# A change to a kernel

A Trainium2 kernel in raw Bass. Each change is traced through the code before it is run; then its result is given, and at the end why.

## The kernel

This version passes the check below. Parts that the changes do not touch are left out, as marked.

~~~python
from contextlib import ExitStack
import numpy as np
import concourse.bass as bass
from concourse import mybir
F32 = mybir.dt.float32
I32 = mybir.dt.int32
U32 = mybir.dt.uint32
BF16 = mybir.dt.bfloat16
ALU = mybir.AluOpType
ACT = mybir.ActivationFunctionType
X = mybir.AxisListType.X
P = 128
K = 4
R = 8
BATCH = 7
TM = 256
EPS = 1e-5
NO_NODE = 1 << 20
APART = 1 << 21
RSQRT_SEED = 0x5F3759DF
def tiles_of(n_nodes):
    tiles = -(-n_nodes // P)
    return -(-tiles // BATCH) * BATCH
def groups_of(n_edges):
    groups = -(-n_edges // (P * K))
    return -(-groups // R) * R
def row(t, i):
    return t[:, bass.ds(i, 1), :].rearrange("p o c -> p (o c)")
def col(t, i):
    return t[:, bass.ds(i, 1)]
class Steps:
    def __init__(self, engine, semaphore):
        self.engine, self.semaphore, self.n = engine, semaphore, 0
    def __call__(self, instruction):
        self.n += 1
        instruction.then_inc(self.semaphore, 1)
        self.engine.wait_ge(self.semaphore, self.n)
    def restart(self):
        self.engine.sem_clear(self.semaphore)
        self.n = 0
def build(nc, n_nodes, x, edges, dst_line, dst_next, gnn_W, gnn_b, ln1_g, ln1_b, Wx, bx, Wq, Wk, Wv, Wo, bo,
          ln2_g, ln2_b, W1, b1, W2, b2, Wg, bg, EW1, Eb1, EW2, Eb2, out):
    T = x.shape[0] // P
    NP = T * P
    C = x.shape[1]
    CC = C // P
    NG = edges.shape[0]
    F = W1.shape[1]
    FC = F // P
    DH, KR = Wq.shape
    H = C // DH
    QK = H * KR
    NX = EW1.shape[0]
    CAP = NP + TM
    MT = (2 * NP + NX * (TM - 1)) // TM
    MT += MT % 2
    HALVES = TM // P
    NI = -(-NP // TM)
    GP = NG // R
    NB = T // BATCH
    LAST = n_nodes - (T - 1) * P
    PAD_TILES = [t for t in range(T) if n_nodes - t * P < P]
    table = nc.dram_tensor("xn_table", [NP, C], F32, kind="Internal").ap()
    regions = nc.dram_tensor("expert_rows", [NX * CAP + TM, C + 1], F32, kind="Internal").ap()
    answers = nc.dram_tensor("expert_answers", [2 * NP, C], F32, kind="Internal").ap()
    ctx = ExitStack()
    with ctx:
        def sb(name, shape, dt=F32, scope=ctx):
            return scope.enter_context(nc.sbuf_tensor(name, shape, dt))
        def sem(name):
            return ctx.enter_context(nc.semaphore(name))
# ... lines 72 to 83 left out
        eb2_t = sb("eb2_t", [P, 2, C], scope=late)
        xrow = sb("xrow", [P, 2, HALVES, C + 1], scope=late)
        xcol = sb("xcol", [P, CC, TM], scope=late)
        hid = sb("hid", [P, FC, TM], scope=late)
# ... lines 88 to 98 left out
        first = sb("first", [R, GP], scope=scan)
        scan.close()
        G = sb("G", [P, R, K, C + 1], scope=early)
# ... lines 102 to 119 left out
        before = sb("before", [P, P], BF16, scope=early)
# ... lines 121 to 141 left out
        ek = sb("ek", [P, 2, QK], scope=setup)
# ... lines 143 to 202 left out
        bank = [ctx.enter_context(nc.psum_tensor(f"bank{i}", [P, 512], F32)) for i in range(8)]
# ... lines 204 to 218 left out
        S = {n: sem(n) for n in names}
        x_in = [sem(f"x_in{b}") for b in range(NB)]
        edge_in = [sem(f"edge_in{r}") for r in range(R)]
        gathered = [sem(f"gathered{r}") for r in range(R)]
        hidden = [sem(f"hidden{i}") for i in range(FC // 2)]
        gelued = [sem(f"gelued{i}") for i in range(FC // 2)]
        expert_in = [sem(f"expert_in{j}") for j in range(2)]
        expert_out = [sem(f"expert_out{j}") for j in range(2)]
        back_in = [sem(f"back_in{b}") for b in range(2)]
        N_WEIGHTS = 17
        block = ctx.enter_context(nc.Block())
        @block.sync
        def _(sp):
# ... lines 232 to 237 left out
            sp.dma_start(first_i[:], edges[:, 0:1, K:K + 1].rearrange("(r g) a b -> r (g a b)", r=R),
                         allow_slow_non_contiguous=True).then_inc(S["edges_scanned"], 16)
            for tile, src in ((wx, Wx), (wo, Wo), (gw, gnn_W), (w1, W1), (w2, W2), (wg, Wg)):
                sp.dma_start(tile[:], src.rearrange("(c p) n -> p c n", p=P)).then_inc(S["weights_loaded"], 16)
            for n, src in enumerate((ln1_g, ln1_b, ln2_g, ln2_b, bx)):
                sp.dma_start(lncol[:, n, :], src.rearrange("(c p) -> p c", p=P),
                             allow_slow_non_contiguous=True).then_inc(S["weights_loaded"], 16)
            sp.dma_start(b1c[:], b1.rearrange("(c p) -> p c", p=P), allow_slow_non_contiguous=True).then_inc(S["weights_loaded"], 16)
            sp.dma_start(b2r[:], b2.partition_broadcast(P)).then_inc(S["weights_loaded"], 16)
            sp.dma_start(gbr[:], gnn_b.partition_broadcast(P)).then_inc(S["weights_loaded"], 16)
            sp.dma_start(bgr[:], bg.partition_broadcast(P)).then_inc(S["weights_loaded"], 16)
            sp.dma_start(attend[QK:QK + 1, :], bo.partition_broadcast(1)).then_inc(S["weights_loaded"], 16)
            sp.dma_start(eb1[:].rearrange("p (e c) -> p e c", e=NX), Eb1.rearrange("e (c p) -> p e c", p=P),
                         allow_slow_non_contiguous=True).then_inc(S["weights_loaded"], 16)
            sp.wait_ge(S["heads_zeroed"], 1)
            for h in range(H):
                at, cc = h * DH % P, h * DH // P
                for start, width, src in ((KR * h, KR, Wq), (QK + KR * h, KR, Wk), (2 * QK + DH * h, DH, Wv)):
                    sp.dma_start(heads[at:at + DH, cc, start:start + width], src).then_inc(S["blocks_loaded"], 16)
            for b in range(NB):
                sp.wait_ge(S["xn_done"], BATCH * (b + 1))
                sp.dma_start(table[b * BATCH * P:(b + 1) * BATCH * P, :].rearrange("(t p) c -> p t c", p=P),
                             xn[:, b * BATCH:(b + 1) * BATCH, :]).then_inc(S["table_stored"], 16)
            sp.wait_ge(S["bounds_done"], 1)
            laps = sp.value_load(bounds[0:1, T + 2:T + 3], min_val=1, max_val=T)
            with sp.Fori(0, laps) as lap:
                with sp.Fori(0, NG // R) as b:
                    for r in range(R):
                        sp.wait_ge(S["groups_free"], lap * NG + b * R + (r + 1))
                        sp.dma_start(edge[:, r, :], edges[bass.ds(b * R + r, 1), :, :]
                                     .rearrange("o p k -> (o p) k")).then_inc(edge_in[r], 16)
            def load_expert(i, j):
                expert = sp.value_load(route_i[0:1, bass.ds(i, 1)], min_val=0, max_val=NX - 1)
                start = sp.value_load(route_i[0:1, bass.ds(i + MT, 1)], min_val=0, max_val=NX * CAP)
                sp.dma_start(xrow[:, j, :, :], regions[bass.ds(start, TM), :]
                             .rearrange("(h p) c -> p h c", p=P)).then_inc(expert_in[j], 16)
                sp.dma_start(ew1[:, j, :, :], EW1[bass.ds(expert, 1), :, :]
                             .rearrange("o (c p) f -> p (o c) f", p=P)).then_inc(expert_in[j], 16)
                sp.dma_start(ew2[:, j, :, :], EW2[bass.ds(expert, 1), :, :]
                             .rearrange("o (c p) f -> p (o c) f", p=P)).then_inc(expert_in[j], 16)
                sp.dma_start(eb1_t[:, j, :], eb1[:, bass.ds(expert * FC, FC)]).then_inc(expert_in[j], 16)
                sp.dma_start(eb2_t[:, j, :], Eb2[bass.ds(expert, 1), :].rearrange("o c -> (o c)")
                             .partition_broadcast(P)).then_inc(expert_in[j], 16)
            sp.wait_ge(S["tables_done"], 1)
            for e in range(NX):
                start = sp.value_load(route_i[0:1, 2 * MT + e:2 * MT + e + 1], min_val=0, max_val=NX * CAP)
                for h in range(HALVES):
                    sp.dma_start(regions[bass.ds(start + h * P, P), :], filler[:]).then_inc(S["filled"], 16)
            for h in range(HALVES):
                sp.dma_start(regions[NX * CAP + h * P:NX * CAP + (h + 1) * P, :], filler[:]).then_inc(S["filled"], 16)
            sp.wait_ge(S["filled"], 16 * HALVES * (NX + 1))
            sp.wait_ge(S["scattered"], 32 * T)
            for j in range(2):
                load_expert(j, j)
            with sp.Fori(1, MT // 2) as pair:
                for j in range(2):
                    sp.wait_ge(S["answer_done"], pair * 2 + (j - 1))
                    load_expert(pair * 2 + j, j)
            for j in range(2):
                sp.wait_ge(expert_out[j], 16 * HALVES * (MT // 2))
            for b in range(NB):
                if b >= 2:
                    sp.wait_ge(S["out_done"], 2 * BATCH * (b - 1))
                for k in range(2):
                    at = k * NP + b * BATCH * P
                    sp.dma_start(back[:, b % 2, k, :, :], answers[at:at + BATCH * P, :]
                                 .rearrange("(t p) c -> p t c", p=P)).then_inc(back_in[b % 2], 16)
        @block.gpsimd
        def _(pool):
# ... lines 307 to 320 left out
            def scatter(s):
                pool.wait_ge(S["places_done"], s + 1)
                pool.sem_inc(S["scatters_begun"], 1)
                for k in range(2):
                    pool.indirect_dma_start(out=regions[:, :],
                                            out_offset=bass.IndirectOffsetOnAxis(ap=place_i[:, k:k + 1], axis=0),
                                            in_=sent[:, k, :], in_offset=None).then_inc(S["scattered"], 16)
            pool.wait_ge(S["bounds_done"], 1)
            nc.gpsimd.memset(G[:, :, :, C:C + 1], 1.0).then_inc(S["ring_has_ones"], 1)
            laps = pool.value_load(bounds[0:1, T + 2:T + 3], min_val=1, max_val=T)
            next_tile = pool.alloc_register("next_tile")
            its_end = pool.alloc_register("its_end")
            pool.reg_mov(next_tile, 0)
            pool.reg_load(its_end, bounds[0:1, 2:3])
            pool.wait_ge(S["table_stored"], 16 * NB)
            with pool.Fori(0, laps * (NG // R)) as b:
                for r in range(R):
                    pool.wait_ge(edge_in[r], (b + 1) * 16)
                    pool.sem_inc(S["gathers_begun"], 1)
                    for k in range(K):
                        pool.indirect_dma_start(
                            out=G[:, r, k, 0:C], out_offset=None, in_=table[:, :],
                            in_offset=bass.IndirectOffsetOnAxis(ap=edge[:, r, k:k + 1], axis=0)
                        ).then_inc(gathered[r], 16)
                    pool.wait_ge(gathered[(r - 1) % R], (b + (1 if r else 0)) * (16 * K))
                    pool.sem_inc(S["groups_ready"], 1)
                with pool.While(lambda: pool.snap(its_end) < (b + 1) * R - 1):
                    scatter(pool.snap(next_tile, min_val=0, max_val=T - 1))
                    pool.reg_add(next_tile, next_tile, 1)
                    pool.reg_load(its_end, bounds[0:1, bass.ds(pool.snap(next_tile, min_val=0, max_val=T - 1) + 2, 1)])
            pool.wait_ge(gathered[R - 1], laps * (NG // R) * (16 * K))
            pool.sem_inc(S["groups_ready"], 1)
            with pool.Fori(pool.snap(next_tile, min_val=0, max_val=T - 1), T) as s:
                scatter(s)
            with pool.Fori(0, MT // 2) as pair:
                for j in range(2):
                    pool.wait_ge(S["answer_done"], pair * 2 + (j + 1))
                    pool.sem_inc(S["answers_begun"], 1)
                    for h in range(HALVES):
                        pool.indirect_dma_start(out=answers[:, :],
                                                out_offset=bass.IndirectOffsetOnAxis(ap=home[:, j, h:h + 1], axis=0),
                                                in_=ans[:, j, h, :], in_offset=None,
                                                bounds_check=2 * NP - 1, oob_is_err=False
                                                ).then_inc(expert_out[j], 16)
        @block.vector
        def _(dve):
            v = nc.vector
            step = Steps(dve, S["steps_dve"])
            def rsqrt(y, var, width):
                ve, t = nw[:, 0, 0:width], nw[:, 1, 0:width]
                step(v.tensor_scalar(ve, var, EPS, None, ALU.add))
                step(v.tensor_scalar(t.bitcast(I32), ve.bitcast(I32), 1, None, ALU.logical_shift_right))
                step(v.tensor_scalar(y.bitcast(I32), t.bitcast(I32), -1.0, float(RSQRT_SEED), ALU.mult, ALU.add))
                for _ in range(3):
                    step(v.tensor_tensor(t, y, y, ALU.mult))
                    step(v.scalar_tensor_tensor(t, t, -0.5, ve, ALU.mult, ALU.mult))
                    step(v.scalar_tensor_tensor(y, t, 1.5, y, ALU.add, ALU.mult))
            def spread(src, tiles):
                for i, t in enumerate(tiles):
                    ins = v.bn_stats(stats7[:, i, :], row(src, t))
                step(ins)
                for i in range(BATCH):
                    ins = v.bn_aggr(mvb[:, i, :], stats7[:, i, :])
                step(ins)
                rsqrt(rsb[:], mvb[:, :, 1], BATCH)
            def bc(ap, shape):
                return ap.to_broadcast(shape)
            for b in range(NB):
                dve.wait_ge(x_in[b], 16)
                spread(acc, [b * BATCH + i for i in range(BATCH)])
# ... lines 391 to 413 left out
            step(v.tensor_reduce(wrong[:], dline[:], X, ALU.add))
            step(v.tensor_copy(first[:], first_i[:]))
            step(v.tensor_tensor(below[:], bc(first[:].unsqueeze(1), [R, T, GP]),
                                 bc(tend[0:R, :].unsqueeze(2), [R, T, GP]), ALU.is_lt))
            step(v.tensor_reduce(nbelow[:], below[:], X, ALU.add))
# ... lines 419 to 422 left out
            step(v.tensor_scalar(gl[:, 0, :], bank[0][:, 0:T], -1.0, 0.0, ALU.add, ALU.max))
            step(v.tensor_scalar(gl[:, 0, T - 1:T], gl[:, 0, T - 1:T], float(NG - 1), None, ALU.max))
            step(v.tensor_scalar(fsum[:], bank[1][:, 0:1], 1.0, None, ALU.min))
            step(v.tensor_scalar(gl[:, 1, :], tbase[:, 0, :], float(NG) / P, float(NG - 1), ALU.mult, ALU.add))
            step(v.tensor_tensor(gl[:, 1, :], gl[:, 1, :], gl[:, 0, :], ALU.subtract))
            step(v.scalar_tensor_tensor(gl[:, 0, :], gl[:, 1, :], fsum[:], gl[:, 0, :], ALU.mult, ALU.add))
# ... lines 429 to 445 left out
            step(ins)
            dve.sem_inc(S["fold_copied"], 1)
            dve.wait_ge(S["constants_folded"], 1)
            for c in range(CC):
                v.tensor_scalar(w1[:, c, :], w1[:, c, :], lncol[:, 2, c:c + 1], None, ALU.mult)
            step(v.tensor_copy(fconst[:], bank[4][:, 0:2 * QK + C]))
            step(v.tensor_tensor(b1f[:], bank[5][:, 0:FC], b1c[:], ALU.add))
            with dve.Fori(0, NB) as b:
                step.restart()
                spread(xn, [b * BATCH + i for i in range(BATCH)])
                step(v.tensor_copy(mv[:, bass.ds(b * BATCH, BATCH), :], mvb[:]))
                step(v.tensor_copy(rs[:, bass.ds(b * BATCH, BATCH)], rsb[:]))
                for i in range(BATCH):
                    t = b * BATCH + i
                    dve.wait_ge(S["z_transposed"], b * BATCH + (i if i == 0 else i - 1))
                    v.tensor_scalar(z[:, i % 2, 0:C], row(xn, t), mvb[:, i, 0:1], rsb[:, i:i + 1],
                                    ALU.subtract, ALU.mult).then_inc(S["z_done"], 1)
                dve.wait_ge(S["logits_done"], (b + 1) * BATCH)
                v.tensor_tensor(logit[:, bass.ds(b * BATCH, BATCH), :],
                                bank[6][:, 0:BATCH * 2 * QK].rearrange("p (t c) -> p t c", t=BATCH),
                                bc(fconst[:, 0:2 * QK].unsqueeze(1), [P, BATCH, 2 * QK]),
                                ALU.add).then_inc(S["logits_taken"], 1)
            dve.wait_ge(S["logits_taken"], NB)
            for t in PAD_TILES:
                if n_nodes > t * P:
                    step(v.tensor_scalar(logit[:, t, QK:], logit[:, t, QK:], padneg[:], None, ALU.add))
                else:
                    step(v.tensor_scalar(logit[:, t, QK:], logit[:, t, QK:], -1e30, None, ALU.add))
            q = logit[:, :, 0:QK].rearrange("p t (h r) -> p t h r", r=KR)
# ... lines 475 to 487 left out
            step(v.tensor_reduce(red, q, X, ALU.add))
            step(v.reciprocal(qred[:], qred[:]))
            step(v.tensor_tensor(q, q, redb, ALU.mult))
            with dve.Fori(0, NB) as b:
                for i in range(BATCH):
                    t = b * BATCH + i
                    dve.wait_ge(S["kz_done"], b * BATCH + (i if i == 0 else i - 1))
                    v.tensor_scalar(z[:, i % 2, 0:C], row(xn, t), row(mv, t)[:, 0:1], col(rs, t),
                                    ALU.subtract, ALU.mult).then_inc(S["z_done"], 1)
            dve.wait_ge(S["kz_done"], T)
            step(v.tensor_copy(kz[:, 0:C + 1], bank[7][0:QK, 0:C + 1]))
            step(v.reciprocal(kz[:, C + 1:C + 2], kz[:, C:C + 1]))
            v.tensor_scalar(kz[:, 0:C], kz[:, 0:C], kz[:, C + 1:C + 2], None, ALU.mult).then_inc(S["kz_scaled"], 1)
            dve.wait_ge(S["kz_transposed"], 1)
            v.tensor_copy(kzT[:].rearrange("p c q -> p (c q)"), bank[0][:, 0:CC * QK]).then_inc(S["kzT_copied"], 1)
            dve.wait_ge(S["kv_done"], 1)
# ... lines 504 to 509 left out
            def visit(t, u, nodes):
                dve.wait_ge(S["groups_ready"], u + 2)
                for pair in range(K // 2):
                    dve.wait_ge(S["onehot_used"], (u + t) * 2 + (pair + 1))
                    for k in (2 * pair, 2 * pair + 1):
                        ins = v.tensor_scalar(onehot[:, k, :], nodes, row(edge, u % R)[:, K + k:K + k + 1], None,
                                              ALU.is_equal)
                    ins.then_inc(S["onehot_done"], 1)
            def attention(t, tp1):
                v.tensor_copy(q_t[:], row(logit, t)[:, 0:QK]).then_inc(S["q_staged"], 1)
                step(v.tensor_scalar(node[:, 0, :], lane[:], tbase[:, 0, :][:, bass.ds(t, 1)], None, ALU.add))
                step(v.tensor_scalar(node[:, 1, :], lane[:], tbase[:, 1, :][:, bass.ds(t, 1)], None, ALU.add))
                dve.wait_ge(S["fx_done"], tp1)
                step(v.tensor_tensor(fx[:], bank[2][:, 0:C], row(xn, t), ALU.add))
                step(v.bn_stats(stats[:], fx[:]))
                step(v.bn_aggr(mv1[:], stats[:]))
                rsqrt(rs1[:], mv1[:, 1:2], 1)
                v.tensor_scalar(z2[:], fx[:], mv1[:, 0:1], rs1[:], ALU.subtract, ALU.mult).then_inc(S["z2_done"], 1)
                step(v.tensor_tensor(part[:], row(acc, t), fx[:], ALU.add))
                step(v.tensor_tensor(part[:], part[:], b2r[:], ALU.add))
            def edges_of(t):
                lo = dve.value_load(bounds[0:1, bass.ds(t, 1)], min_val=0, max_val=T * NG)
                hi = dve.value_load(bounds[0:1, bass.ds(t + 1, 1)], min_val=0, max_val=T * NG)
                visit(t, lo, node[:, 1, :])
                with dve.If(lo < hi):
                    with dve.Fori(lo + 1, hi + 1) as u:
                        visit(t, u, node[:, 0, :])
                dve.wait_ge(S["onehot_used"], (hi + t) * 2 + 4)
            def mean(t):
                sums = bank[0]
                step(v.tensor_scalar(deg[:, 0:1], sums[:, C:C + 1], 1.0, None, ALU.max))
                step(v.reciprocal(deg[:, 1:2], deg[:, 0:1]))
                v.tensor_scalar(agg[:], sums[:, 0:C], deg[:, 1:2], None, ALU.mult).then_inc(S["agg_done"], 1)
                step(v.tensor_tensor(deg[:, 2:3], sums[:, C:C + 1], deg[:, 1:2], ALU.mult))
                step(v.scalar_tensor_tensor(part[:], gbr[:], deg[:, 2:3], part[:], ALU.mult, ALU.add))
            def route(s, sp1):
                step(v.bn_stats(stats[:], row(acc, s)))
                step(v.bn_aggr(mv1[:], stats[:]))
                rsqrt(rs1[:], mv1[:, 1:2], 1)
                dve.wait_ge(S["scattered"], s * 32)
                v.tensor_scalar(sent[:, 0, 0:C], row(acc, s), mv1[:, 0:1], rs1[:], ALU.subtract,
                                ALU.mult).then_inc(S["z3_done"], 1)
                step(v.tensor_scalar(sent[:, 1, 0:C], row(acc, s), mv1[:, 0:1], rs1[:], ALU.subtract, ALU.mult))
                step(v.tensor_scalar(sent[:, 0, C:C + 1], col(tok, s), 0.0, None, ALU.add))
                step(v.tensor_scalar(sent[:, 1, C:C + 1], col(tok, s), float(NP), None, ALU.add))
                dve.wait_ge(S["gates_done"], sp1)
                step(v.tensor_tensor(lg[:], bank[3][:, C:C + NX], bgr[:], ALU.add))
                step(v.max(top[:], lg[:]))
                step(v.max_index(top_i[:], top[:], lg[:]))
                step(v.tensor_copy(choice[:], top_i[:, 0:2]))
                for k in range(2):
                    step(v.tensor_scalar(pick[:, k, :], lane[:, 0:NX], choice[:, k:k + 1], None, ALU.is_equal))
                v.tensor_tensor(both[:], pick[:, 0, :], pick[:, 1, :], ALU.add).then_inc(S["picks_done"], 1)
                step(v.tensor_tensor(col(gap, s), top[:, 1:2], top[:, 0:1], ALU.subtract))
                dve.wait_ge(S["ranks_done"], sp1)
                step(v.tensor_tensor(slot[:], bank[3][:, C + NX:C + 2 * NX], region8[:, 0:NX], ALU.add))
                step(v.tensor_tensor(taken[:], taken[:], both[:], ALU.add))
                step(v.tensor_tensor(slots[:], pick[:], bc(slot[:].unsqueeze(1), [P, 2, NX]), ALU.mult))
                step(v.tensor_reduce(place[:], slots[:], X, ALU.add))
                v.tensor_copy(place_i[:], place[:]).then_inc(S["places_done"], 1)
            def finish(t, tp1):
                dve.wait_ge(S["y_done"], tp1)
                step(v.tensor_tensor(row(acc, t), bank[4][:, 0:C], part[:], ALU.add))
# ... lines 573 to 578 left out
            with dve.Fori(1, T) as t:
                step.restart()
                tp1 = dve.snap(t + 1)
                attention(t, tp1)
                edges_of(t)
                mean(t)
                route(dve.snap(t - 1), t)
                finish(t, tp1)
            step.restart()
            route(T - 1, T)
            dve.wait_ge(S["picks_counted"], 1)
            count, n_tiles, ends, starts = (cnt[:, i, :] for i in range(4))
            step(v.tensor_copy(count, bank[0][:, 0:NX]))
            step(v.tensor_tensor(many[:], bc(count.unsqueeze(2), [P, NX, NI]), bc(nlane[:].unsqueeze(1), [P, NX, NI]),
                                 ALU.is_gt))
            step(v.tensor_reduce(n_tiles, many[:], X, ALU.add))
# ... lines 595 to 607 left out
            step(v.tensor_tensor(alive, alive, mlane[:], ALU.mult))
            step(v.tensor_tensor(start, start, alive, ALU.add))
            step(v.tensor_scalar(expert, expert, float(NX - 1), None, ALU.min))
            step(v.tensor_copy(route_i[:, 0:MT], expert))
            step(v.tensor_copy(route_i[:, MT:2 * MT], start))
            v.tensor_tensor(route_i[:, 2 * MT:], region8[:, 0:NX], count, ALU.add).then_inc(S["tables_done"], 1)
            with dve.Fori(0, MT // 2) as pair:
                for j in range(2):
                    dve.wait_ge(expert_in[j], (pair + 1) * 80)
                    dve.wait_ge(expert_out[j], pair * (16 * HALVES))
                    v.tensor_copy(home[:, j, :], xrow[:, j, :, C])
                    dve.wait_ge(S["expert_y"], pair * 2 + (j + 1))
                    for h in range(HALVES):
                        ins = v.tensor_tensor(ans[:, j, h, :], bank[4 + h][:, 0:C], eb2_t[:, j, :], ALU.add)
                    ins.then_inc(S["answer_done"], 1)
            dve.wait_ge(S["weights_done"], 1)
            step.restart()
            step(v.tensor_scalar(wgt[:, 0, :], wgt[:, 1, :], 1.0, None, ALU.add))
            step(v.reciprocal(wgt[:, 0, :], wgt[:, 0, :]))
            step(v.tensor_tensor(wgt[:, 1, :], wgt[:, 1, :], wgt[:, 0, :], ALU.mult))
            for b in range(NB):
                dve.wait_ge(back_in[b % 2], 32 * (b // 2 + 1))
                for k in range(2):
                    with dve.Fori(0, BATCH) as i:
                        t = i + b * BATCH
                        v.scalar_tensor_tensor(row(acc, t), row(back[:, b % 2, k, :, :], i),
                                               wgt[:, k, :][:, bass.ds(t, 1)], row(acc, t), ALU.mult,
                                               ALU.add).then_inc(S["out_done"], 1)
                    dve.wait_ge(S["out_done"], BATCH * (2 * b + k + 1))
        @block.scalar
        def _(act):
            a = nc.scalar
            with act.Fori(0, NB) as b:
                for i in range(BATCH):
                    act.wait_ge(S["z_transposed"], b * BATCH + (i + 1))
                    act.wait_ge(S["logits_done"], b * BATCH + (i if i == 0 else i - 1))
                    a.activation(zT[:, i % 2, :, :].rearrange("p c q -> p (c q)"),
                                 bank[i % 2][:, 0:C], ACT.Copy).then_inc(S["zT_copied"], 1)
            act.wait_ge(S["logits_ready"], 1)
            a.activation(logit[:, :, 0:QK], logit[:, :, 0:QK], ACT.Exp).then_inc(S["q_exp"], 1)
            with act.Fori(0, NB) as b:
                for i in range(BATCH):
                    act.wait_ge(S["kz_done"], b * BATCH + (i if i == 0 else i - 1))
                    act.wait_ge(S["logits_ready"], 1)
                    a.activation(ek[:, i % 2, :], row(logit, b * BATCH + i)[:, QK:], ACT.Exp).then_inc(S["ek_done"], 1)
            def tile(t, tp1, routed):
                act.wait_ge(S["q_transposed"], tp1)
                a.activation(qT[0:QK, :], bank[1][0:QK, C:C + P], ACT.Copy).then_inc(S["qT_copied"], 1)
                act.wait_ge(S["z2_transposed"], tp1)
                a.activation(z2T[:].rearrange("p c q -> p (c q)"), bank[1][:, 0:C], ACT.Copy).then_inc(S["z2T_copied"], 1)
                for fc in range(FC):
                    if fc == 0:
                        act.wait_ge(S["hidden_a"], tp1)
                    if fc == FC // 2:
                        act.wait_ge(S["hidden_b"], tp1)
                    ins = a.activation(hT[:, fc, :], bank[5 + fc // 4][:, fc % 4 * P:(fc % 4 + 1) * P], ACT.Gelu,
                                       bias=b1f[:, fc:fc + 1])
                    if fc == FC // 2 - 1:
                        ins.then_inc(S["gelu_a"], 1)
                ins.then_inc(S["gelu_b"], 1)
                if routed:
                    gate(t)
                act.wait_ge(S["agg_transposed"], tp1)
                a.activation(aggT[:].rearrange("p c q -> p (c q)"), bank[7][:, 0:C], ACT.Copy).then_inc(S["aggT_copied"], 1)
            def gate(n):
                act.wait_ge(S["z3_transposed"], n)
                a.activation(z3T[:].rearrange("p c q -> p (c q)"), bank[3][:, 0:C], ACT.Copy).then_inc(S["z3T_copied"], 1)
            act.wait_ge(S["attend_copied"], 1)
            tile(0, 1, False)
            with act.Fori(1, T) as t:
                tile(t, act.snap(t + 1), True)
            gate(T)
            act.wait_ge(S["tables_done"], 1)
            a.activation(wgt[:, 1, :], gap[:], ACT.Exp).then_inc(S["weights_done"], 1)
            def copy_rows(n):
                act.wait_ge(S["rows_transposed"], n)
                a.activation(xcol[:].rearrange("p c q -> p (c q)"), bank[6][:], ACT.Copy).then_inc(S["rows_copied"], 1)
            def gelus(j, n):
                for fc in range(FC):
                    if fc % 2 == 0:
                        act.wait_ge(hidden[fc // 2], n)
                    ins = a.activation(hid[:, fc, :], bank[fc // 2][:, fc % 2 * TM:(fc % 2 + 1) * TM], ACT.Gelu,
                                       bias=eb1_t[:, j, fc:fc + 1])
                    if fc % 2:
                        ins.then_inc(gelued[fc // 2], 1)
            copy_rows(1)
            with act.Fori(0, MT // 2 - 1) as pair:
                for j in range(2):
                    n = act.snap(pair * 2 + (j + 1))
                    gelus(j, n)
                    copy_rows(n + 1)
            gelus(0, MT - 1)
            copy_rows(MT)
            gelus(1, MT)
            for b in range(NB):
                act.wait_ge(S["out_done"], 2 * BATCH * (b + 1))
                act.dma_start(out[b * BATCH * P:(b + 1) * BATCH * P, :].rearrange("(t p) c -> p t c", p=P),
                              acc[:, b * BATCH:(b + 1) * BATCH, :]).then_inc(S["out_stored"], 16)
            act.wait_ge(S["out_stored"], 16 * NB)
        @block.tensor
        def _(pe):
            mm, tr = nc.tensor.matmul, nc.tensor.transpose
            W = 2 * QK + C
            pe.wait_ge(S["columns_repeated"], 1)
            mm(bank[0][:, 0:T], ones_f[0:R, :], nbelow[:], start=True, stop=True)
            mm(bank[1][:, 0:1], ones_f[:], wrong[:], start=True, stop=True).then_inc(S["bounds_counted"], 1)
            for i in range(CC):
                for c in range(CC):
# ... lines 716 to 725 left out
            for i in range(CC):
                mm(bank[4][:, 0:W], rep[:, 0, i, :], fold[:, i, :], start=(i == 0), stop=False)
            for i in range(CC):
                mm(bank[4][:, 0:W], rep[:, 1, i, :], heads[:, i, :], start=False, stop=(i == CC - 1))
            for fc in range(FC):
                for c in range(CC):
                    ins = mm(bank[5][:, fc:fc + 1], w1[:, c, fc * P:(fc + 1) * P], lncol[:, 3, c:c + 1],
                             start=(c == 0), stop=(c == CC - 1))
            ins.then_inc(S["constants_folded"], 1)
            with pe.Fori(0, NB) as b:
                for i in range(BATCH + 1):
                    if i < BATCH:
                        pe.wait_ge(S["z_done"], b * BATCH + (i + 1))
                        for c in range(CC):
                            ins = tr(bank[i % 2][:, c * P:(c + 1) * P], z[:, i % 2, c * P:(c + 1) * P], ident[:])
                        ins.then_inc(S["z_transposed"], 1)
                    if i == 1:
                        pe.wait_ge(S["logits_taken"], b)
                    if i > 0:
                        pe.wait_ge(S["zT_copied"], b * BATCH + i)
                        at = (i - 1) * 2 * QK
                        for c in range(CC):
                            ins = mm(bank[6][:, at:at + 2 * QK], zT[:, (i - 1) % 2, c, :], foldg[:, c, 0:2 * QK],
                                     start=(c == 0), stop=(c == CC - 1))
                        ins.then_inc(S["logits_done"], 1)
            pe.wait_ge(S["kmax_done"], 1)
            tr(bank[0][0:QK, 0:P], kmax[:], ident[:]).then_inc(S["kmax_transposed"], 1)
            pe.wait_ge(S["kmax_spread"], 1)
            tr(bank[1][:, 0:QK], kspread[:], ident[0:QK, 0:QK]).then_inc(S["kmax_back"], 1)
            mm(bank[7][0:QK, 0:C + 1], zero[:, 0:QK], zrow[:], start=True, stop=False, skip_group_check=True)
            with pe.Fori(0, NB) as b:
                for i in range(BATCH):
                    pe.wait_ge(S["z_done"], b * BATCH + (T + i + 1))
                    pe.wait_ge(S["ek_done"], b * BATCH + (i + 1))
                    mm(bank[7][0:QK, 0:C + 1], ek[:, i % 2, :], z[:, i % 2, :], start=False, stop=False,
                       skip_group_check=True).then_inc(S["kz_done"], 1)
            pe.wait_ge(S["kz_scaled"], 1)
            for c in range(CC):
# ... lines 764 to 778 left out
            pe.wait_ge(S["ring_has_ones"], 1)
            pe.sem_inc(S["groups_free"], R)
            pe.sem_inc(S["onehot_used"], K // 2)
            def visit(t, u, first):
                for k in range(K):
                    if k % 2 == 0:
                        pe.wait_ge(S["onehot_done"], (u + t) * 2 + (k // 2 + 1))
                    ins = mm(bank[0][:, 0:C + 1], onehot[:, k, :],
                             G[:, bass.ds(u % R, 1), k, :].rearrange("p o c -> p (o c)"),
                             start=(first and k == 0), stop=False, skip_group_check=True)
                    if k == 0 and not first:
                        ins.then_inc(S["groups_free"], 1)
                    if k % 2:
                        ins.then_inc(S["onehot_used"], 1)
            def gate(n):
                pe.wait_ge(S["z3_done"], n)
                for c in range(CC):
                    ins = tr(bank[3][:, c * P:(c + 1) * P], sent[:, 0, c * P:(c + 1) * P], ident[:])
                ins.then_inc(S["z3_transposed"], 1)
            def gate_logits(n):
                pe.wait_ge(S["z3T_copied"], n)
                for c in range(CC):
                    ins = mm(bank[3][:, C:C + NX], z3T[:, c, :], wg[:, c, :], start=(c == 0), stop=(c == CC - 1))
                ins.then_inc(S["gates_done"], 1)
            def ranks(n):
                pe.wait_ge(S["picks_done"], n)
                mm(bank[3][:, C + NX:C + 2 * NX], before[:], both[:], start=True, stop=False)
                mm(bank[3][:, C + NX:C + 2 * NX], ones_b[:], taken[:], start=False, stop=True
                   ).then_inc(S["ranks_done"], 1)
            def tile(t, n, routed):
                pe.wait_ge(S["q_staged"], n)
                tr(bank[1][0:QK, C:C + P], q_t[:], ident[:]).then_inc(S["q_transposed"], 1)
                pe.wait_ge(S["qT_copied"], n)
                mm(bank[2][:, 0:C], qT[:], attend[:], start=True, stop=True).then_inc(S["fx_done"], 1)
                lo = pe.value_load(bounds[0:1, bass.ds(t, 1)], min_val=0, max_val=T * NG)
                hi = pe.value_load(bounds[0:1, bass.ds(t + 1, 1)], min_val=0, max_val=T * NG)
                visit(t, lo, True)
                with pe.If(lo < hi):
                    with pe.Fori(lo + 1, hi + 1) as u:
                        visit(t, u, False)
                pe.wait_ge(S["z2_done"], n)
                for c in range(CC):
                    ins = tr(bank[1][:, c * P:(c + 1) * P], z2[:, c * P:(c + 1) * P], ident[:])
                ins.then_inc(S["z2_transposed"], 1)
                pe.wait_ge(S["z2T_copied"], n)
                for fc in range(FC):
                    for c in range(CC):
                        ins = mm(bank[5 + fc // 4][:, fc % 4 * P:(fc % 4 + 1) * P], w1[:, c, fc * P:(fc + 1) * P],
                                 z2T[:, c, :], start=(c == 0), stop=(c == CC - 1))
                    if fc == FC // 2 - 1:
                        ins.then_inc(S["hidden_a"], 1)
                ins.then_inc(S["hidden_b"], 1)
                if routed:
                    gate(t)
                pe.wait_ge(S["agg_done"], n)
                for c in range(CC):
                    ins = tr(bank[7][:, c * P:(c + 1) * P], agg[:, c * P:(c + 1) * P], ident[:])
                ins.then_inc(S["agg_transposed"], 1)
                if routed:
                    gate_logits(t)
                pe.wait_ge(S["aggT_copied"], n)
                for c in range(CC):
                    mm(bank[4][:, 0:C], aggT[:, c, :], gw[:, c, :], start=(c == 0), stop=False)
                for fc in range(FC):
                    if fc == 0:
                        pe.wait_ge(S["gelu_a"], n)
                    if fc == FC // 2:
                        if routed:
                            ranks(t)
                        pe.wait_ge(S["gelu_b"], n)
                    ins = mm(bank[4][:, 0:C], hT[:, fc, :], w2[:, fc, :], start=False, stop=(fc == FC - 1))
                ins.then_inc(S["y_done"], 1)
            tile(0, 1, False)
            with pe.Fori(1, T) as t:
                tile(t, pe.snap(t + 1), True)
            gate(T)
            gate_logits(T)
            ranks(T)
            pe.wait_ge(S["places_done"], T)
            mm(bank[0][:, 0:NX], ones_b[:], taken[:], start=True, stop=True).then_inc(S["picks_counted"], 1)
            def rows_of(j, n):
                pe.wait_ge(expert_in[j], n)
                for c in range(CC):
                    for h in range(HALVES):
                        ins = tr(bank[6][:, c * TM + h * P:c * TM + (h + 1) * P], xrow[:, j, h, c * P:(c + 1) * P],
                                 ident[:])
                ins.then_inc(S["rows_transposed"], 1)
            def up(j, n):
                pe.wait_ge(S["rows_copied"], n)
                for fc in range(FC):
                    for c in range(CC):
                        ins = mm(bank[fc // 2][:, fc % 2 * TM:(fc % 2 + 1) * TM],
                                 ew1[:, j, c, fc * P:(fc + 1) * P], xcol[:, c, :], start=(c == 0), stop=(c == CC - 1))
                    if fc % 2:
                        ins.then_inc(hidden[fc // 2], 1)
            def down(j, n, before_it):
                pe.wait_ge(S["answer_done"], before_it)
                for fc in range(FC):
                    if fc % 2 == 0:
                        pe.wait_ge(gelued[fc // 2], n)
                    for h in range(HALVES):
                        ins = mm(bank[4 + h][:, 0:C], hid[:, fc, h * P:(h + 1) * P], ew2[:, j, fc, :],
                                 start=(fc == 0), stop=(fc == FC - 1))
                ins.then_inc(S["expert_y"], 1)
            rows_of(0, 80)
            with pe.Fori(0, MT // 2 - 1) as pair:
                for j in range(2):
                    n = pe.snap(pair * 2 + (j + 1))
                    up(j, n)
                    rows_of(1 - j, (pair + (1 + j)) * 80)
                    down(j, n, pair * 2 + j)
            up(0, MT - 1)
            rows_of(1, MT // 2 * 80)
            down(0, MT - 1, MT - 2)
            up(1, MT)
            down(1, MT, MT - 1)
def kernel(**inputs):
    import concourse.bacc as _bacc
    from concourse.bass_utils import run_bass_kernel_spmd as _run
    a = {n: np.ascontiguousarray(v) for n, v in inputs.items()}
    n_nodes, width = a["x"].shape
    n_edges = a["src"].shape[0]
    rows, groups = tiles_of(n_nodes) * P, groups_of(n_edges)
    x = np.zeros((rows, width), np.float32)
    x[:n_nodes] = a["x"]
    src = np.zeros(groups * P * K, np.int32)
    src[:n_edges] = a["src"]
    dst = np.full(groups * P * K + 1, NO_NODE, np.int32)
    dst[:n_edges] = a["dst"]
    edges = np.concatenate([src.reshape(groups, P, K), dst[:-1].reshape(groups, P, K)], axis=2)
    given = {"x": x, "edges": np.ascontiguousarray(edges), "dst_line": dst[:-1].copy(), "dst_next": dst[1:].copy()}
    for n in ("gnn_W", "gnn_b", "mix_ln1_g", "mix_ln1_b", "mix_Wx", "mix_bx", "mix_Wq", "mix_Wk", "mix_Wv",
              "mix_Wo", "mix_bo", "mix_ln2_g", "mix_ln2_b", "mix_W1", "mix_b1", "mix_W2", "mix_b2",
              "ffn_Wg", "ffn_bg", "ffn_W1", "ffn_b1", "ffn_W2", "ffn_b2"):
        given[n] = a["L0_" + n]
    nc = _bacc.Bacc("TRN2", target_bir_lowering=False, num_devices=1)
    aps = [nc.dram_tensor(f"in_{n}", v.shape, mybir.dt.from_np(v.dtype), kind="ExternalInput").ap()
           for n, v in given.items()]
    out = nc.dram_tensor("out", (rows, width), F32, kind="ExternalOutput").ap()
    build(nc, n_nodes, *aps, out)
    r = _run(nc, [{f"in_{n}": v for n, v in given.items()}], core_ids=[0])
    return r.results[0]["out"][:n_nodes]
~~~

## The check

Each version is built for the chip and then run in the instruction-level simulator with its race detector on. The run must end, and the outputs must be finite and agree with the reference within bounds. A version can fail by a data race, a semaphore race, a deadlock, NaN or inf, wrong values, a read of memory that it has not written, or a refusal by the build. The simulator fills memory that was never written with NaN and refuses most reads of bytes that still belong to an earlier tile. The race detector takes semaphore waits and drains, with what follows from them, as order. Queue order serves between TensorE's matmuls and transposes, except in the row-tile case below; on another engine it does not order a compute instruction's write after an earlier compute instruction's read, whatever the distance. It also counts as data races, when nothing orders them, two engines on one PSUM bank and 32-partition quadrant, reads included; two matmuls from different row tiles of one tiling mode into one bank and quadrant; and two Pool instructions in which different Q7 cores both read or both write the same 16 partitions, the cores being counted from each operand's start partition. A wait on an engine's compute instruction covers its earlier compute instructions. Most reads of SBUF or PSUM bytes last written under another tensor's name are refused, padding included.

## Change 1, to the kernel above

~~~diff
--- before.py
+++ after.py
@@ -28,6 +28,8 @@
     return t[:, bass.ds(i, 1), :].rearrange("p o c -> p (o c)")
 def col(t, i):
     return t[:, bass.ds(i, 1)]
+def slot_free(b, i):
+    return b * BATCH + (i + 1 if i or BATCH % 2 == 0 else 2)
 class Steps:
     def __init__(self, engine, semaphore):
         self.engine, self.semaphore, self.n = engine, semaphore, 0
@@ -291,7 +293,7 @@
                 load_expert(j, j)
             with sp.Fori(1, MT // 2) as pair:
                 for j in range(2):
-                    sp.wait_ge(S["answer_done"], pair * 2 + (j - 1))
+                    sp.wait_ge(S["answer_done"], pair * 2 + j)
                     load_expert(pair * 2 + j, j)
             for j in range(2):
                 sp.wait_ge(expert_out[j], 16 * HALVES * (MT // 2))
@@ -333,28 +335,34 @@
             pool.reg_mov(next_tile, 0)
             pool.reg_load(its_end, bounds[0:1, 2:3])
             pool.wait_ge(S["table_stored"], 16 * NB)
-            with pool.Fori(0, laps * (NG // R)) as b:
+            def fill_ring(b, blocks, first):
                 for r in range(R):
-                    pool.wait_ge(edge_in[r], (b + 1) * 16)
+                    pool.wait_ge(edge_in[r], blocks * 16)
                     pool.sem_inc(S["gathers_begun"], 1)
                     for k in range(K):
                         pool.indirect_dma_start(
                             out=G[:, r, k, 0:C], out_offset=None, in_=table[:, :],
                             in_offset=bass.IndirectOffsetOnAxis(ap=edge[:, r, k:k + 1], axis=0)
                         ).then_inc(gathered[r], 16)
-                    pool.wait_ge(gathered[(r - 1) % R], (b + (1 if r else 0)) * (16 * K))
+                    if r > 0:
+                        pool.wait_ge(gathered[r - 1], blocks * (16 * K))
+                    elif not first:
+                        pool.wait_ge(gathered[R - 1], b * (16 * K))
                     pool.sem_inc(S["groups_ready"], 1)
-                with pool.While(lambda: pool.snap(its_end) < (b + 1) * R - 1):
+                with pool.While(lambda: pool.snap(its_end) < blocks * R - 1):
                     scatter(pool.snap(next_tile, min_val=0, max_val=T - 1))
                     pool.reg_add(next_tile, next_tile, 1)
                     pool.reg_load(its_end, bounds[0:1, bass.ds(pool.snap(next_tile, min_val=0, max_val=T - 1) + 2, 1)])
+            fill_ring(0, 1, True)
+            with pool.Fori(1, laps * (NG // R)) as b:
+                fill_ring(b, pool.snap(b + 1), False)
             pool.wait_ge(gathered[R - 1], laps * (NG // R) * (16 * K))
             pool.sem_inc(S["groups_ready"], 1)
             with pool.Fori(pool.snap(next_tile, min_val=0, max_val=T - 1), T) as s:
                 scatter(s)
             with pool.Fori(0, MT // 2) as pair:
                 for j in range(2):
-                    pool.wait_ge(S["answer_done"], pair * 2 + (j + 1))
+                    pool.wait_ge(S["answer_done"], pair * 2 + (j + 2))
                     pool.sem_inc(S["answers_begun"], 1)
                     for h in range(HALVES):
                         pool.indirect_dma_start(out=answers[:, :],
@@ -450,6 +458,7 @@
                 v.tensor_scalar(w1[:, c, :], w1[:, c, :], lncol[:, 2, c:c + 1], None, ALU.mult)
             step(v.tensor_copy(fconst[:], bank[4][:, 0:2 * QK + C]))
             step(v.tensor_tensor(b1f[:], bank[5][:, 0:FC], b1c[:], ALU.add))
+            dve.sem_inc(S["logits_taken"], 1)
             with dve.Fori(0, NB) as b:
                 step.restart()
                 spread(xn, [b * BATCH + i for i in range(BATCH)])
@@ -457,15 +466,15 @@
                 step(v.tensor_copy(rs[:, bass.ds(b * BATCH, BATCH)], rsb[:]))
                 for i in range(BATCH):
                     t = b * BATCH + i
-                    dve.wait_ge(S["z_transposed"], b * BATCH + (i if i == 0 else i - 1))
+                    dve.wait_ge(S["z_transposed"], slot_free(b, i))
                     v.tensor_scalar(z[:, i % 2, 0:C], row(xn, t), mvb[:, i, 0:1], rsb[:, i:i + 1],
                                     ALU.subtract, ALU.mult).then_inc(S["z_done"], 1)
-                dve.wait_ge(S["logits_done"], (b + 1) * BATCH)
+                dve.wait_ge(S["logits_done"], (b + 1) * BATCH + 2)
                 v.tensor_tensor(logit[:, bass.ds(b * BATCH, BATCH), :],
                                 bank[6][:, 0:BATCH * 2 * QK].rearrange("p (t c) -> p t c", t=BATCH),
                                 bc(fconst[:, 0:2 * QK].unsqueeze(1), [P, BATCH, 2 * QK]),
                                 ALU.add).then_inc(S["logits_taken"], 1)
-            dve.wait_ge(S["logits_taken"], NB)
+            dve.wait_ge(S["logits_taken"], 1 + NB)
             for t in PAD_TILES:
                 if n_nodes > t * P:
                     step(v.tensor_scalar(logit[:, t, QK:], logit[:, t, QK:], padneg[:], None, ALU.add))
@@ -491,10 +500,10 @@
             with dve.Fori(0, NB) as b:
                 for i in range(BATCH):
                     t = b * BATCH + i
-                    dve.wait_ge(S["kz_done"], b * BATCH + (i if i == 0 else i - 1))
+                    dve.wait_ge(S["kz_done"], slot_free(b, i))
                     v.tensor_scalar(z[:, i % 2, 0:C], row(xn, t), row(mv, t)[:, 0:1], col(rs, t),
                                     ALU.subtract, ALU.mult).then_inc(S["z_done"], 1)
-            dve.wait_ge(S["kz_done"], T)
+            dve.wait_ge(S["kz_done"], 2 + T)
             step(v.tensor_copy(kz[:, 0:C + 1], bank[7][0:QK, 0:C + 1]))
             step(v.reciprocal(kz[:, C + 1:C + 2], kz[:, C:C + 1]))
             v.tensor_scalar(kz[:, 0:C], kz[:, 0:C], kz[:, C + 1:C + 2], None, ALU.mult).then_inc(S["kz_scaled"], 1)
@@ -546,7 +555,6 @@
                 step(v.bn_stats(stats[:], row(acc, s)))
                 step(v.bn_aggr(mv1[:], stats[:]))
                 rsqrt(rs1[:], mv1[:, 1:2], 1)
-                dve.wait_ge(S["scattered"], s * 32)
                 v.tensor_scalar(sent[:, 0, 0:C], row(acc, s), mv1[:, 0:1], rs1[:], ALU.subtract,
                                 ALU.mult).then_inc(S["z3_done"], 1)
                 step(v.tensor_scalar(sent[:, 1, 0:C], row(acc, s), mv1[:, 0:1], rs1[:], ALU.subtract, ALU.mult))
@@ -582,9 +590,12 @@
                 attention(t, tp1)
                 edges_of(t)
                 mean(t)
+                with dve.If(t > 1):
+                    dve.wait_ge(S["scattered"], (t - 1) * 32)
                 route(dve.snap(t - 1), t)
                 finish(t, tp1)
             step.restart()
+            dve.wait_ge(S["scattered"], (T - 1) * 32)
             route(T - 1, T)
             dve.wait_ge(S["picks_counted"], 1)
             count, n_tiles, ends, starts = (cnt[:, i, :] for i in range(4))
@@ -611,15 +622,20 @@
             step(v.tensor_copy(route_i[:, 0:MT], expert))
             step(v.tensor_copy(route_i[:, MT:2 * MT], start))
             v.tensor_tensor(route_i[:, 2 * MT:], region8[:, 0:NX], count, ALU.add).then_inc(S["tables_done"], 1)
-            with dve.Fori(0, MT // 2) as pair:
+            dve.sem_inc(S["answer_done"], 1)
+            def add_bias(pair, pairs, first):
                 for j in range(2):
-                    dve.wait_ge(expert_in[j], (pair + 1) * 80)
-                    dve.wait_ge(expert_out[j], pair * (16 * HALVES))
+                    dve.wait_ge(expert_in[j], pairs * 80)
+                    if not first:
+                        dve.wait_ge(expert_out[j], pair * (16 * HALVES))
                     v.tensor_copy(home[:, j, :], xrow[:, j, :, C])
                     dve.wait_ge(S["expert_y"], pair * 2 + (j + 1))
                     for h in range(HALVES):
                         ins = v.tensor_tensor(ans[:, j, h, :], bank[4 + h][:, 0:C], eb2_t[:, j, :], ALU.add)
                     ins.then_inc(S["answer_done"], 1)
+            add_bias(0, 1, True)
+            with dve.Fori(1, MT // 2) as pair:
+                add_bias(pair, dve.snap(pair + 1), False)
             dve.wait_ge(S["weights_done"], 1)
             step.restart()
             step(v.tensor_scalar(wgt[:, 0, :], wgt[:, 1, :], 1.0, None, ALU.add))
@@ -639,15 +655,15 @@
             a = nc.scalar
             with act.Fori(0, NB) as b:
                 for i in range(BATCH):
-                    act.wait_ge(S["z_transposed"], b * BATCH + (i + 1))
-                    act.wait_ge(S["logits_done"], b * BATCH + (i if i == 0 else i - 1))
+                    act.wait_ge(S["z_transposed"], b * BATCH + (i + 3))
+                    act.wait_ge(S["logits_done"], slot_free(b, i))
                     a.activation(zT[:, i % 2, :, :].rearrange("p c q -> p (c q)"),
                                  bank[i % 2][:, 0:C], ACT.Copy).then_inc(S["zT_copied"], 1)
             act.wait_ge(S["logits_ready"], 1)
             a.activation(logit[:, :, 0:QK], logit[:, :, 0:QK], ACT.Exp).then_inc(S["q_exp"], 1)
             with act.Fori(0, NB) as b:
                 for i in range(BATCH):
-                    act.wait_ge(S["kz_done"], b * BATCH + (i if i == 0 else i - 1))
+                    act.wait_ge(S["kz_done"], slot_free(b, i))
                     act.wait_ge(S["logits_ready"], 1)
                     a.activation(ek[:, i % 2, :], row(logit, b * BATCH + i)[:, QK:], ACT.Exp).then_inc(S["ek_done"], 1)
             def tile(t, tp1, routed):
@@ -732,6 +748,9 @@
                     ins = mm(bank[5][:, fc:fc + 1], w1[:, c, fc * P:(fc + 1) * P], lncol[:, 3, c:c + 1],
                              start=(c == 0), stop=(c == CC - 1))
             ins.then_inc(S["constants_folded"], 1)
+            pe.sem_inc(S["z_transposed"], 2)
+            pe.sem_inc(S["logits_done"], 2)
+            pe.sem_inc(S["kz_done"], 2)
             with pe.Fori(0, NB) as b:
                 for i in range(BATCH + 1):
                     if i < BATCH:
@@ -740,7 +759,7 @@
                             ins = tr(bank[i % 2][:, c * P:(c + 1) * P], z[:, i % 2, c * P:(c + 1) * P], ident[:])
                         ins.then_inc(S["z_transposed"], 1)
                     if i == 1:
-                        pe.wait_ge(S["logits_taken"], b)
+                        pe.wait_ge(S["logits_taken"], b + 1)
                     if i > 0:
                         pe.wait_ge(S["zT_copied"], b * BATCH + i)
                         at = (i - 1) * 2 * QK
@@ -871,8 +890,8 @@
                                  ew1[:, j, c, fc * P:(fc + 1) * P], xcol[:, c, :], start=(c == 0), stop=(c == CC - 1))
                     if fc % 2:
                         ins.then_inc(hidden[fc // 2], 1)
-            def down(j, n, before_it):
-                pe.wait_ge(S["answer_done"], before_it)
+            def down(j, n):
+                pe.wait_ge(S["answer_done"], n)
                 for fc in range(FC):
                     if fc % 2 == 0:
                         pe.wait_ge(gelued[fc // 2], n)
@@ -886,12 +905,12 @@
                     n = pe.snap(pair * 2 + (j + 1))
                     up(j, n)
                     rows_of(1 - j, (pair + (1 + j)) * 80)
-                    down(j, n, pair * 2 + j)
+                    down(j, n)
             up(0, MT - 1)
             rows_of(1, MT // 2 * 80)
-            down(0, MT - 1, MT - 2)
+            down(0, MT - 1)
             up(1, MT)
-            down(1, MT, MT - 1)
+            down(1, MT)
 def kernel(**inputs):
     import concourse.bacc as _bacc
     from concourse.bass_utils import run_bass_kernel_spmd as _run
~~~

### Trace

1. The hunks, in the diff's order.
- New helper `slot_free(b, i)`: with BATCH = 7 it gives 7b+2 for i = 0 and 7b+i+1 for i ≥ 1.
- SP: the `answer_done` threshold before `load_expert` rises by 1.
- Pool: the gather loop becomes `fill_ring`, with block 0 peeled. The `gathered[R-1]` wait is absent in block 0. The answers' `answer_done` wait rises by 1.
- DVE: `sem_inc(logits_taken, 1)`; waits on `z_transposed`, `logits_done`, `logits_taken` and `kz_done` are shifted.
- DVE: the `scattered` wait leaves `route` and goes to its two callers, inside `If(t > 1)` in the loop.
- DVE: `sem_inc(answer_done, 1)`; `add_bias` has pair 0 peeled.
- ACT: `z_transposed`, `logits_done` and `kz_done` waits are shifted.
- PE: `sem_inc` by 2 on three semaphores; the `logits_taken` wait rises by 1; `down` waits for n.
No tensor, shape or bank changes, so no space sum is needed.

2. `z_transposed` on DVE. The old thresholds in real transposes were 7b for i = 0 and 7b+i-1 otherwise. After PE's +2 these should be 7b+2 and 7b+i+1, which is what `slot_free` returns. By hand for b = 0: i = 0 waits for 2, i = 1 for 2, i = 2 for 3 (transpose 0, the last reader of slot 0), i = 6 for 7 (five transposes, i = 0 to 4, and slot 0 was last used by i = 4). For b = 1, i = 0: slot 0 was last used by i = 6 of batch 0, the seventh transpose, and 9 - 2 = 7 covers it. For b = 1, i = 1: slot 1 was last used by i = 5, the sixth; 9 covers it. Each slot is held until its reader is done.

3. Can the first wait block for ever? PE executes `pe.sem_inc(S["z_transposed"], 2)` straight after issuing the `constants_folded` matmuls, before its loop waits on `z_done`. DVE needs `constants_folded` earlier, and that does not depend on `z_transposed`. The initial 2 arrives, and no cycle exists.

4. Can different increments meet one of these waits? All increments of `z_transposed`, `logits_done` and `kz_done` in the printed lines come from PE. The `sem_inc` stands before every `then_inc`, and the first real transpose needs `z_done` ≥ 1, which DVE raises only after seeing 2. A sequencer increment may fire ahead of outstanding matmuls, as the Trainium skill's PSUM page warns, so does any wait use that 2 as a completion signal? None does: value 2 stands only for free slots. The matmuls that precede it are covered by `constants_folded`, an engine-attached increment.

5. ACT, first loop. `z_transposed` ≥ 7b+i+3 is i+1 real transposes, as before. `logits_done` ≥ `slot_free(b, i)` is 7b or 7b+i-1 real ones, the former values. zT slot 0 at b = 1, i = 0 needs the seventh logits matmul: 9 - 2 = 7. PE's transpose into `bank[i % 2]` still depends on `z_done` and on an earlier trip's `zT_copied` wait; those lines are unchanged. The last trip, b = NB-1, i = 6, waits for T+2, exactly the total.

6. `logits_done` on DVE: (b+1)·7+2 against a total of 7(b+1)+2 after batch b; it is reached only when all seven are done, so the read of bank 6 is ordered. `logits_taken`: DVE adds 1 before its loop, and PE waits for b+1 at i = 1. For b = 0 that is the initial 1; for b = 1 it is 2, meaning batch 0 has been read out of bank 6. The final DVE wait 1+NB equals the total. A leftover unshifted reader would be visible in the printed text; none is.

7. `kz_done`: base 2, then T real. DVE and ACT use `slot_free`; the closing wait is 2+T. For b = 0, i = 0 DVE overwrites z slot 0, last read by the transposes of the first pass. That order comes from `logits_done` ≥ T+2, which DVE has already awaited, and an increment on a PE matmul covers earlier PE work. The ek slots follow the same counts: i = 2 waits for 3, one real matmul, the reader of slot 0.

8. Gathers. Old block 0, r = 0 waited `gathered[7]` for 0, which did nothing; the peeled call drops it and still executes `groups_ready` += 1. For r = 1 to 7 the threshold is `blocks`·64 = 64, as before. Block 1: r = 0 waits `gathered[7]` ≥ 64, r ≥ 1 waits 128, and `edge_in[r]` ≥ 32. Last block: `blocks` = laps·NG/R, the old b+1. The closing wait after the loop is unchanged, so `groups_ready` still totals groups + 1. Visit u needs u+2, so group u is proven gathered.

9. The `While` bound is `blocks * R - 1`: 7 for block 0, the old value. Its body keeps `next_tile` and `its_end` in the same registers, and `snap` reads them afresh at each emission. Two emissions give two loops over one running state. If NG/R·laps is 1, `Fori(1, 1)` would have to run no trip. The printed code guards a possibly empty Fori with `If(lo < hi)`, on DVE and on PE, so zero-trip behaviour is not shown; the graph's size is not shown either. With more than 4096 edges the question does not arise. It stays a small residual risk.

10. `scattered`. `route(s)` used to wait for 32s just before writing `sent`. Which writes does that protect? `sent` and, later in `route`, `place_i`, both read by scatter DMAs. In the loop s = t-1, so `(t - 1) * 32` is the same number; t = 1 skips a wait for 0, t = 2 waits 32, and the tail waits (T-1)·32 before `route(T - 1, T)`. The new place is earlier, before `bn_stats`. Could that deadlock? Scatter s-1 needs `places_done` ≥ s, raised at the end of the previous `route`, and Pool's gathers need `groups_free`, raised by PE in visits that do not depend on this route. The position differs from the old one only by DVE-local steps, so no other engine's dependency moves across it.

11. `If(t > 1)` holds one wait and no stepped instruction, so the Python counter in `Steps` stays equal to the semaphore on both branches. DVE already uses `If` on register values in `edges_of`.

12. `answer_done`: base 1 from DVE after `tables_done`. SP pair 1, j = 0 waits for 2, answer 0 done, before reloading slot 0; pair 1, j = 1 waits for 3. Pool pair 0, j = 0 waits for 2; its last is MT-2+3 = MT+1, the total. PE `down(0, 1)` waits for 1, the base; `down(1, 2)` for 2, answer 0 read out of banks 4 and 5; `down(1, MT)` for MT, answer MT-2 done. Does the base arrive in time? DVE emits it before its first `expert_in` wait, so it does.

13. `add_bias(0, 1, True)`: `expert_in[j]` ≥ 80, no `expert_out` wait (formerly 0), `expert_y` ≥ 1 and 2. For pair 1: 160, `expert_out[j]` ≥ 32, which is both halves' DMAs of pair 0 finished, then `home` and `ans` are rewritten. `dve.snap(pair + 1)` follows the form used elsewhere. MT counts at least 2·NP/256 tiles, so the loop from 1 is fed.

14. Weighing. Every shifted wait matches its base increment, and each dropped wait had threshold 0. The riskiest new access is the rewrite of `sent` with its wait now behind `If(t > 1)`; `dve.wait_ge(S["scattered"], (t - 1) * 32)` closes it. What remains is an empty Fori on a tiny graph and left-out lines. The forecast is a pass.

Verdict before the run: it passes the check (chance of passing: 86 in 100).

### Result

The version passed the check.

## Why change 1 passed

A near version failed with a data race:

~~~text
RaceCondition: Single-core race (core 0)
WRITE(ek) without proper synchronization with prior op READ(ek) which is PE instruction #236, but this WRITE is only synchronized with PE instructions through #235.
Prior Instruction I-3133 :  PE Matmult wait:S[ek_done]>=R[PE_tmp_3130] out=[dt.float32@bank7_set:[[512, 32], [1, 257]]] in=[dt.float32@z_set:[[514, 128], [1, 257]], dt.float32@ek_set:[[64, 128], [1, 32]]] start_tensor_calc=False stop_tensor_calc=False tile_size=(128, 32) tile_position=(0, 0)  update:S[kz_done]++1
[cut]
~~~

From that version to this one (the hunks that bear on the fault; 11 others are left out):

~~~diff
--- before.py
+++ after.py
@@ -29,4 +29,6 @@
 def col(t, i):
     return t[:, bass.ds(i, 1)]
+def slot_free(b, i):
+    return b * BATCH + (i + 1 if i or BATCH % 2 == 0 else 2)
 class Steps:
     def __init__(self, engine, semaphore):
@@ -497,5 +501,5 @@
                 for i in range(BATCH):
                     t = b * BATCH + i
-                    dve.wait_ge(S["kz_done"], t + 1)
+                    dve.wait_ge(S["kz_done"], slot_free(b, i))
                     v.tensor_scalar(z[:, i % 2, 0:C], row(xn, t), row(mv, t)[:, 0:1], col(rs, t),
                                     ALU.subtract, ALU.mult).then_inc(S["z_done"], 1)
@@ -654,5 +664,5 @@
             with act.Fori(0, NB) as b:
                 for i in range(BATCH):
-                    act.wait_ge(S["kz_done"], b * BATCH + (i + 1))
+                    act.wait_ge(S["kz_done"], slot_free(b, i))
                     act.wait_ge(S["logits_ready"], 1)
                     a.activation(ek[:, i % 2, :], row(logit, b * BATCH + i)[:, QK:], ACT.Exp).then_inc(S["ek_done"], 1)
~~~

The tightest place is the batch wrap. BATCH is 7, so `i = 6` of one batch and `i = 0` of the next both use `ek[:, i % 2, :]` slot 0, with only the seventh `kz_done` matmul in between as reader. `pe.sem_inc(S["kz_done"], 2)` adds 2 to every count. A uniform `b * BATCH + (i + 1)` therefore gives 8 at b = 1, i = 0: six real matmuls, one short. `slot_free(b, i)` returns 7 + 2 = 9 there, seven real matmuls; for i ≥ 1 it equals the uniform count.

The near version had the uniform line on ACT. Its message fits: the WRITE of `ek` is synchronized through PE instruction #235, while the reader is #236. That this is the wrap from batch 0 is likely; the message gives no trip number.

The near version's `dve.wait_ge(S["kz_done"], t + 1)` is short for `z` at the same wrap (not run as a separate failure). The near version's `zT` lines are not printed; in this version `z_transposed` at `i + 3` also orders that wrap, since the eighth transpose follows the seventh logits matmul in PE's program.

The rule, from the check's text: order comes from waits and drains, with what follows from them, and on engines other than TensorE queue order does not order a compute instruction's write after an earlier compute instruction's read. The unchanged kernel had `i if i == 0 else i - 1`.

On a chip. No chip run of this version is shown, and a pass in the simulator leaves that open.

The trace in hindsight. The forecast was right. Step 2 decided it: it tested the wrap at b = 1, i = 0, found 9 - 2 = 7 and matched that with the seventh reader. Step 7 carried the same helper over to `kz_done`, but worked `ek` only at i = 2 and not at the wrap, where the near version broke. Two sentences were loose. In step 5, `z_transposed` ≥ 7b+i+3 stands for 7b+i+1 real transposes, of which i+1 belong to batch b. Step 6 said that a leftover unshifted reader would be visible in the printed text, but lines that the changes do not touch are left out, so one could have stood there; the pass, not the trace, answers that. Step 14 named `sent` as the riskiest access; its count of (t - 1) * 32 holds, though the shown failure lay at `ek`. The pass leaves step 9's doubt about an empty `Fori(1, 1)` open, since the size of the test graph is not printed.

To carry over. When waits on a two-slot buffer indexed by `i % 2` are rebased by a starting credit, recount the first trip of the second batch: with an odd batch length the same slot is used twice running, so, unless another wait already orders that reader, that trip must wait for one more reader than the uniform formula gives.
